# A change to a kernel

A Trainium2 kernel in raw Bass. Each change is traced through the code before it is run; then its result is given, and at the end why.

## The inputs

From the reference program:

~~~python
kernel_name = 'mk_gnn_resnorm_d4_gnn_r8_548fa7'
~~~

The reference program's inputs, by name, type and shape:

~~~text
x: float32 [6250, 128]
src: int32 [106250]
dst: int32 [106250]
edge_type_4: int32 [106250]
L0_gnn_W_proj: float32 [128, 128]
L0_gnn_a_src: float32 [1, 4, 32]
L0_gnn_a_tgt: float32 [1, 4, 32]
L0_gnn_bias: float32 [128]
L1_gnn_W_msg: float32 [128, 128]
L1_gnn_W_self: float32 [128, 128]
L1_gnn_b_self: float32 [128]
L1_gnn_gamma: float32 [128]
L1_gnn_beta: float32 [128]
L2_gnn_w_i: float32 [128]
L2_gnn_w_j: float32 [128]
L3_gnn_weight: float32 [5, 128, 128]
L3_gnn_bias: float32 [5, 128]
~~~

## The kernel

This version passes the check below. Parts that the changes do not touch are left out, as marked.

~~~python
import numpy as np
from contextlib import ExitStack
import concourse.bass as bass
from concourse import mybir
FP = mybir.dt.float32
BF = mybir.dt.bfloat16
I32 = mybir.dt.int32
ALU = mybir.AluOpType
ACT = mybir.ActivationFunctionType
AXX = mybir.AxisListType.X
RMAX = bass.bass_isa.ReduceOp.max
ds = bass.ds
P = 128
N = 6250
E = 106250
D = 128
H = 4
DR = 1 + 3 * H
DH = D // H
R = 4
NB = -(-N // P)
NP = NB * P
LAST = N - (NB - 1) * P
U = 8
RING = 4
K = -(-E // (P * U * RING)) * U * RING
GROUPS = K // U
# ... lines 28 to 32 left out
TG = -(-K // P)
KP = TG * P
W = 96
GP = P // U
WIDE = NP + W
FAR = 32768
BIG_F = 3.38e38
# ... lines 40 to 46 left out
HALF = 4 * P
class Chain:
    def __init__(self, eng, sem, start=0):
        self.eng, self.sem, self.start, self.n = eng, sem, start, 0
    def step(self, ins):
        self.n += 1
        ins.then_inc(self.sem, 1)
        self.eng.wait_ge(self.sem, self.start + self.n)
class Node:
    def __init__(self, sem, name):
        self.sums_ready = sem(f"{name}_n_sums")
        self.turned = sem(f"{name}_n_turned")
        self.taken = sem(f"{name}_n_taken")
        self.x_in, self.x_used = sem(f"{name}_n_xin"), sem(f"{name}_n_xused")
        self.chain, self.part_chain = sem(f"{name}_n_chain"), sem(f"{name}_n_pchain")
        self.root_in, self.root_out = sem(f"{name}_n_rin"), sem(f"{name}_n_rout")
        self.inverted, self.scaled = sem(f"{name}_n_inv"), sem(f"{name}_n_scaled")
        self.rows_ready, self.stored = sem(f"{name}_n_rows"), sem(f"{name}_n_stored")
        self.rows_turned, self.copied = sem(f"{name}_n_rturned"), sem(f"{name}_n_copied")
        self.multiplied, self.kept = sem(f"{name}_n_mult"), sem(f"{name}_n_kept")
        self.parts, self.parts_out = sem(f"{name}_n_parts"), sem(f"{name}_n_pout")
def per(ap, n):
    return ap.unsqueeze(len(ap.shape)).to_broadcast([*ap.shape, n])
def times(ap, n):
    return ap.unsqueeze(1).to_broadcast([ap.shape[0], n, *ap.shape[1:]])
def build(nc, x, xT, src, dst, etype, w_proj, a_src, a_tgt, bias0, w_msgT, w_selfT, b_self,
# ... lines 73 to 75 left out
    with ctx:
        def sb(name, shape, dt=FP):
            return ctx.enter_context(nc.sbuf_tensor(name, shape, dt))
        def sem(name):
            return nc.alloc_semaphore(name=name)
# ... lines 81 to 87 left out
        T0W = dram("target_terms0", (NP + W, 3 * H), BF)
# ... lines 89 to 93 left out
        T0 = dram("table0", (NP, D + H))
# ... lines 95 to 102 left out
        XBUF = sb("XBUF", [P, WIDE])
        X = XBUF[:, 0:NP].rearrange("p (b f) -> p b f", f=D)
        BIG = sb("BIG", [P, H * WIDE])
# ... lines 106 to 120 left out
        RELROW = sb("RELROW", [P, KP])
# ... lines 122 to 141 left out
        IDENT = sb("IDENT", [P, P])
# ... lines 143 to 147 left out
        SC = sb("SC", [P, 16])
# ... lines 149 to 158 left out
        ZERO = sb("ZERO", [P, P])
        G = sb("G", [P, RING, U, D + H])
# ... lines 161 to 168 left out
        GW = sb("GW", [P, 2, U, D])
        GF = G[:].rearrange("p r u f -> p (r u f)")
        SA, SX, YS, SD = (GF[:, i * 2 * HALF:(i + 1) * 2 * HALF].rearrange("p (q n) -> p q n", q=2) for i in range(4))
        SD = SD[0:DR]
        GWF = GW[:].rearrange("p q u f -> p (q u f)")
        YW = GWF[:, 0:8 * (D + H)].rearrange("p (u f) -> p u f", f=D + H)
        WS = GWF[:, 8 * (D + H):8 * (D + H) + 5 * D]
        WB = PROD[:]
        ROWT, PENT = PROD[:, 0:KP], PROD[:, KP:2 * KP]
        ST = sb("ST", [P, NB, 2 * H])
        BN6 = sb("BN6", [P, 2, 4, 6])
        SM = sb("SM", [P, 2, 4, 8])
        PS = [ctx.enter_context(nc.psum_tensor(f"PS{i}", [P, 512], FP)) for i in range(8)]
# ... lines 182 to 188 left out
        def half(turn, b):
            return turn * 2 + b, 4 - b, turn * 7 + 4 * b, turn * 7 * P + HALF * b
        def passes(eng):
# ... lines 192 to 198 stand in the diff
                              for i in range(5, 9))
            flat = lambda y: y.rearrange("p g e -> p (g e)")
            MK = BIG[:, 9 * KP:9 * KP + KP // 2].bitcast(BF).rearrange("p (g e) -> p g e", e=P)
            LB = BIG[:, 9 * KP + KP // 2:10 * KP].bitcast(BF).rearrange("p (g e) -> p g e", e=P)
            idx3 = BIG[:, 10 * KP:11 * KP].bitcast(I32)
            bmin = sb("bmin", [P, TG])
            gmin = sb("gmin", [TG, GP])
            gexp = sb("gexp", [TG, P])
            bm = sb("bm", [P, TG])
            order_i = sb("order_i", [TG, GP], I32)
            order = sb("order", [TG, GP])
# ... lines 210 to 213 left out
            iotas, red_in, red_out = sem("iotas"), sem("red_in"), sem("red_out")
            ident_ready, rows_ready, turned = sem("ident_ready"), sem("rows_ready"), sem("turned")
            base_ready, mask_ready, stored = sem("base_ready"), sem("mask_ready"), sem("stored")
# ... lines 217 to 223 stand in the diff
                    for to, of in ((DSTP[1:1 + E], dst), (SRCP[0:E], src), (TYPP[0:E], etype)):
                        sp.dma_start(to.rearrange("(a b) -> a b", b=850),
                                     of.rearrange("(a b) -> a b", b=850)).then_inc(padded, 16)
# ... lines 227 to 233 left out
                    for to, of in ((Rd, DSTP[1:]), (Rp, DSTP[0:KP * P]), (Rs, SRCP), (Rt, TYPP)):
                        sp.dma_start(to, lay(of)).then_inc(rows_in, 16)
                    sp.wait_ge(base_ready, 1)
                    sp.dma_start(BASED.rearrange("(g i) -> g i", i=GP), gmin[:]).then_inc(stored, 16)
# ... lines 238 to 241 left out
                    sp.wait_ge(mask_ready, 1)
                    sp.dma_start(MASKD.rearrange("(g p e) -> p g e", p=P, e=P), MK[:]).then_inc(stored, 16)
                    sp.wait_ge(idx3_ready, 1)
                    sp.dma_start(IDX3D, idx3).then_inc(stored, 16)
                    sp.wait_ge(base_in, 16)
# ... lines 247 to 264 stand in the diff
                    g.memset(neg[:], -1)
                    g.memset(zero, 0)
                    g.drain().then_inc(pads, 1)
# ... lines 268 to 271 left out
                    g.iota(PART[:], [[1, 1]], base=0, channel_multiplier=1,
                           allow_small_or_imprecise_dtypes=True)
                    g.iota(order_i[:], [[1, GP]], base=1, channel_multiplier=GP)
# ... lines 275 to 280 stand in the diff
                    v.memset(EPS[:], LN_EPS)
                    v.memset(ONE[:], 1.0)
                    v.memset(BASE[:], 0)
                    dve.wait_ge(iotas, 1)
                    v.tensor_scalar(IDENT[:], IOTA[:], ipart, None, ALU.is_equal).then_inc(ident_ready, 1)
# ... lines 286 to 288 left out
                    ch.step(v.tensor_scalar(order[:], order[:], float(2 * P), -4.0 * P, ALU.mult, ALU.add))
                    ch.step(v.tensor_scalar(order[:], order[:], float(2 * P * CHUNKS), None, ALU.min))
                    v.memset(XBUF[:, N:WIDE], 0.0)
                    v.memset(ZERO[:], 0.0).then_inc(zeroed, 1)
                    dve.wait_ge(x_in, 48)
# ... lines 294 to 311 stand in the diff
                    ch.step(v.tensor_reduce(SC[0:TG, 4:5], order[:], AXX, ALU.max))
# ... lines 313 to 332 stand in the diff
                            ins = v.tensor_copy(to[:, g0 * P:g1 * P], PS[2 * n + h][:, 0:(g1 - g0) * P])
                    ch.step(ins)
# ... lines 335 to 337 left out
                    dve.wait_ge(red_out, 1)
                    v.tensor_scalar(SC[:, 8:9], SC[:, 5:6], float(W), None, ALU.is_ge)
# ... lines 340 to 342 left out
                    ch.step(v.tensor_copy(FLAG[:, 0:2], SC[:, 5:7]))
                    ch.step(v.tensor_scalar(FLAG[:, 0:1], FLAG[:, 0:1], 5, None, ALU.logical_shift_right))
# ... lines 345 to 426 stand in the diff
                    v.tensor_reduce(SC[:, 14:15], ST[:, :, 0:H], XY, ALU.min)
# ... lines 428 to 435 stand in the diff
                    ch.step(v.tensor_tensor(SC[:, 1:2], SC[:, 1:2], SC[:, 0:1], ALU.add))
                    is_wide(ch, SC[:, 1:2], FLAG[:, 2:3])
                    ch.step(v.scalar_tensor_tensor(SHIFT0[:], SC[:, 0:1], SLOPE0, SC[:, 0:1], ALU.mult, ALU.max))
                    ch.step(v.tensor_scalar(NSHIFT0[:], SHIFT0[:], -1.0, None, ALU.mult))
                    ch.step(v.scalar_tensor_tensor(SC[:, 2:3], SC[:, 3:4], SLOPE0, SC[:, 3:4], ALU.mult, ALU.max))
                    ch.step(v.tensor_tensor(SC[:, 2:3], SHIFT0[:], SC[:, 2:3], ALU.subtract))
# ... lines 442 to 447 stand in the diff
            a.copy(IC[:], rows[:, 0:AHEAD]).then_inc(ready, RING)
        def next_indices(act, rows, pss, turn, b, rows_used, ready):
            k = act.snap(turn * AHEAD + (b * U + AHEAD), min_val=AHEAD, max_val=K + AHEAD - U)
            act.wait_ge(rows_used, number(pss, turn, b) + 1)
            a.copy(IC[:, b * U:(b + 1) * U], rows[:, ds(k, U)]).then_inc(ready, 1)
# ... lines 453 to 469 left out
        def place_windows(ch):
            v.tensor_scalar(BASE[:], BASE0[:], SHIFT[0:1, 0:1], float(NP), ALU.add, ALU.min)
            v.tensor_scalar(ROWT, RELROW[:], SHIFT[:, 0:1], -1.0, ALU.subtract, ALU.max)
            ch.step(v.tensor_scalar(REL[:], REL0[:], SHIFT[:, 0:1], None, ALU.subtract))
            v.tensor_scalar(ROWB[:], ROWT, 255.0, None, ALU.min)
            v.tensor_scalar(PEN[:], REL[:], 0.0, GONE, ALU.is_lt, ALU.mult)
            ch.step(v.tensor_scalar(PENT, REL[:], float(W), GONE, ALU.is_ge, ALU.mult))
            v.tensor_scalar(SHIFT[:], SHIFT[:], float(W), None, ALU.add)
            ch.step(v.tensor_tensor(PEN[:], PEN[:], PENT, ALU.add))
            pass_wait(ch.eng)
        def select(q, k):
            return v.tensor_tensor(SEL[:, q], times(IOTAP, U), per(REL[:, ds(k, U)], W), ALU.is_equal)
# ... lines 482 to 485 left out
        def window(eng, reg):
            return eng.snap(reg, min_val=0, max_val=NP)
        def add_window(dve, w, q, sum_chain, before, den_chain=None):
# ... lines 489 to 499 left out
        def load_turn(sp, reg, pss, turn, table, n, placed_rows, terms, row_in, win_in):
            for b in range(RING):
                at = sp.snap(turn * RING + (b + 1), min_val=1, max_val=GROUPS)
# ... lines 503 to 541 left out
        def start_acts(act, S):
            act.sem_inc(S.rows_ready, 1)
            act.sem_inc(S.copied, 1)
        def start_pe(pe, S):
            pe.sem_inc(S.turned, 1)
# ... lines 547 to 550 left out
        def copy_sums(act, S, n, blk, nb, with_den):
            act.wait_ge(S.turned, n + 1)
# ... lines 553 to 556 left out
        def turn_sums(pe, S, n, nb, with_den):
            pe.wait_ge(S.sums_ready, n + 1)
            pe.wait_ge(S.taken, n + 1)
            if not with_den:
                pe.wait_ge(S.kept, n + 1)
# ... lines 562 to 566 left out
            last.then_inc(S.turned, 1)
# ... lines 568 to 589 left out
        def write_rows(act, S, n, blk, nb, to, stored):
# ... lines 591 to 597 left out
            ins.then_inc(S.rows_ready, 1)
            act.wait_ge(S.rows_ready, n + 2)
            a.copy(to[:, ds(blk, nb), :], rows(NSX, nb))
        def turn_rows(pe, S, n, nb):
            pe.wait_ge(S.rows_ready, n + 2)
# ... lines 603 to 606 left out
        def copy_turned(act, S, n, nb):
            act.wait_ge(S.rows_turned, n + 2)
            act.wait_ge(S.multiplied, n + 1)
            a.copy(NST[:, 0:nb * P], PS[6][:, 0:nb * P]).then_inc(S.copied, 1)
        def load_x(sp, S, n, blk):
            sp.wait_ge(S.x_used, n + 1)
            pass_wait(sp)
            sp.dma_start(rows(XIN, 2), x[ds(blk * P, 2 * P), :].rearrange("(b p) f -> p b f", p=P)).then_inc(S.x_in, 16)
        def mix_neighbours(dve, S, n, blk, nb):
# ... lines 616 to 619 left out
            dve.wait_ge(S.turned, n + 2)
            v.tensor_copy(DEG[:, ds(blk, nb)], den[:, :, 0])
            dve.wait_ge(S.rows_ready, n + 1)
# ... lines 623 to 628 left out
            dve.wait_ge(S.x_in, n * 16 + 16)
# ... lines 630 to 634 left out
        def store_rows1(act, S, blk, nb):
            act.dma_start(T1.rearrange("(b p) f -> p b f", p=P)[:, ds(blk, nb), :], rows(NSX, nb)).then_inc(S.stored, 16)
        def self_term(pe, S, n, nb):
            pe.wait_ge(S.copied, n + 2)
            pe.wait_ge(S.kept, n + 1)
# ... lines 640 to 643 left out
        def keep_self(act, S, n, blk, nb):
            act.wait_ge(S.multiplied, n + 2)
            a.copy(HS[:, ds(blk, nb), :], rows(PS[7], nb)).then_inc(S.kept, 1)
        def messages(pe, S, n, nb):
# ... lines 648 to 651 left out
            last.then_inc(S.turned, 1)
# ... lines 653 to 684 left out
        def keep_scores(dve, S, n, blk, nb):
            ch = Chain(dve, S.part_chain, n * 5)
            both = PS[7][:, 0:2 * nb].rearrange("p (b f) -> p b f", f=2)
# ... lines 688 to 753 left out
                def _(dve):
                    with dve.If(is_general(dve)):
                        with dve.Fori(0, NODE_TURNS) as turn:
                            for b in range(2):
                                i, nb, blk, col = half(turn, b)
                                dve.wait_ge(stored[b], turn * 16 + 16)
                                v.tensor_tensor(YW[:, 4 * b:4 * b + nb, 0:D], XB[:, ds(blk, nb), :],
                                                per(RDEN[:, ds(blk, nb)], D), ALU.mult).then_inc(made, 1)
                    dve.nop()
# ... lines 763 to 769 left out
        def edges0():
            ic_ready, opened, sel_ready, pe_done = sem("e0_ic"), sem("e0_opened"), sem("e0_sel"), sem("e0_pe")
# ... lines 772 to 844 left out
                def _(pool):
                    gather_rows(pool, T0, D + H, ic_ready, opened, gathered, rows_used, 0)
# ... lines 847 to 980 left out
        def again0():
            red_in, red_out, guard_in, guard_out = sem("a0_red_in"), sem("a0_red_out"), sem("a0_gin"), sem("a0_gout")
# ... lines 983 to 986 left out
                def _(sp):
                    with sp.If(out_of_order(sp, 5)):
                        with sp.Fori(0, CHUNKS) as n:
                            load_x(sp, S, n, n * 2)
                        sp.wait_ge(S.x_in, 16 * CHUNKS)
                    sp.nop()
# ... lines 993 to 1011 left out
                def _(pool):
                    with pool.If(out_of_order(pool, 5)):
                        pool.wait_ge(red_in, 1)
                        g.partition_all_reduce(SC[:, 1:2], SC[:, 0:1], P, RMAX).then_inc(red_out, 1)
                    pool.nop()
                @block.tensor
                def _(pe):
                    with pe.If(out_of_order(pe, 5)):
                        start_pe(pe, S)
                        with pe.Fori(0, CHUNKS) as n:
                            turn_sums(pe, S, n, 2, True)
                            turn_rows(pe, S, n, 2)
                            self_term(pe, S, n, 2)
                    pe.nop()
# ... lines 1026 to 1042 left out
        def rest0():
# ... lines 1044 to 1049 left out
                def _(sp):
                    whole = NB - 1 - LEFT
                    sp.dma_start(XIN[0:LAST, whole * P:(whole + 1) * P], x[(NB - 1) * P:N]).then_inc(tail, 16)
                    sp.dma_start(rows(XIN, whole),
                                 x[LEFT * P:(NB - 1) * P].rearrange("(b p) f -> p b f", p=P)).then_inc(S.x_in, 16)
                    sp.wait_ge(tail, 16)
# ... lines 1056 to 1068 left out
                def _(pe):
                    start_pe(pe, S)
                    turn_sums(pe, S, 0, NB - LEFT, True)
                    pe.wait_ge(tri_ready, 1)
                    pe.wait_ge(deg_ready, 1)
                    t.matmul(PS[0][:, 0:NB], TRI, DEG[:], start=True, stop=True)
                    t.matmul(PS[1][:, 0:NB], ONE[:], DEG[:], start=True, stop=True).then_inc(counted, 1)
                    turn_rows(pe, S, 0, NB - LEFT)
                    self_term(pe, S, 0, NB - LEFT)
# ... lines 1078 to 1097 left out
        def edges1():
            ic_ready, opened, sel_ready, pe_done = sem("e1_ic"), sem("e1_opened"), sem("e1_sel"), sem("e1_pe")
# ... lines 1100 to 1152 left out
                def _(pool):
                    gather_rows(pool, T1, D, ic_ready, opened, gathered, pe_done, 2)
# ... lines 1155 to 1237 left out
        def again1():
# ... lines 1239 to 1241 left out
                def _(sp):
                    with sp.If(out_of_order(sp, 4)):
                        sp.sem_inc(S.stored, 16)
                        sp.sem_inc(S.parts_out, 16)
                        with sp.Fori(0, CHUNKS) as n:
                            store_rows2(sp, S, n, n * 2, 2)
                        sp.wait_ge(S.stored, 16 * CHUNKS + 16)
                        sp.wait_ge(S.parts_out, 16 * CHUNKS + 16)
                    sp.nop()
# ... lines 1251 to 1262 left out
                def _(pe):
                    with pe.If(out_of_order(pe, 4)):
                        start_pe(pe, S)
                        with pe.Fori(0, CHUNKS) as n:
                            messages(pe, S, n, 2)
                            turn_rows(pe, S, n, 2)
                            scores(pe, S, n, 2)
                    pe.nop()
                @block.vector
                def _(dve):
                    with dve.If(out_of_order(dve, 4)):
                        start_dve(dve, S)
                        dve.sem_inc(S.kept, 1)
                        with dve.Fori(0, CHUNKS) as n:
                            mix_messages(dve, S, n, n * 2, 2)
                            scales(dve, S, n * 2 + 2, n, 2)
                            keep_scores(dve, S, n, n * 2, 2)
                    dve.nop()
        def rest1():
            chain, red_in, red_out = sem("r1_chain"), sem("r1_redin"), sem("r1_redout")
# ... lines 1283 to 1286 left out
                def _(sp):
                    sp.sem_inc(S.stored, 16)
                    sp.sem_inc(S.parts_out, 16)
                    store_rows2(sp, S, 0, LEFT, nb)
                    sp.wait_ge(S.stored, 32)
                    sp.wait_ge(S.parts_out, 32)
                @block.scalar
                def _(act):
                    start_acts(act, S)
                    copy_sums(act, S, 0, LEFT, nb, False)
                    root(act, S, 1, nb)
                    root(act, S, 2, nb)
                    write_rows(act, S, 0, LEFT, nb, XB, True)
                    copy_turned(act, S, 0, nb)
                @block.tensor
                def _(pe):
                    start_pe(pe, S)
                    messages(pe, S, 0, nb)
                    turn_rows(pe, S, 0, nb)
                    scores(pe, S, 0, nb)
                @block.gpsimd
                def _(pool):
                    pool.wait_ge(red_in, 1)
                    g.partition_all_reduce(SC[:, 8:10], SC[:, 0:2], P, RMAX).then_inc(red_out, 1)
# ... lines 1311 to 1337 left out
        def exact0():
            arrived, read, chain, run_chain = sem("x0_arrived"), sem("x0_read"), sem("x0_chain"), sem("x0_run")
            ic_ready, gathered, turned, done = sem("x0_ic"), sem("x0_gathered"), sem("x0_turned"), sem("x0_done")
# ... lines 1341 to 1361 left out
                def _(act):
                    with act.If(act.value_load(FLAG[0:1, 2:3], min_val=0, max_val=1) > 0):
                        with act.Fori(0, K) as tile:
                            act.wait_ge(read, tile + 1)
                            a.copy(IC[:, 0:1], SRC[:, ds(tile, 1)]).then_inc(ic_ready, 1)
                    act.nop()
                @block.gpsimd
                def _(pool):
                    with pool.If(pool.value_load(FLAG[0:1, 2:3], min_val=0, max_val=1) > 0):
                        with pool.Fori(0, K) as tile:
                            pool.wait_ge(ic_ready, tile + 1)
                            pool.sem_inc(started, 1)
                            pool.indirect_dma_start(
                                out=G[:, 0, 0, :], out_offset=None, in_=T0,
                                in_offset=bass.IndirectOffsetOnAxis(ap=IC[:, 0:1], axis=0)).then_inc(gathered, 16)
                    pool.nop()
# ... lines 1378 to 1423 left out
        def exact2():
            arrived, read, chain, go = sem("x2_arrived"), sem("x2_read"), sem("x2_chain"), sem("x2_go")
            all_done, stored, back, shifts = sem("x2_all"), sem("x2_stored"), sem("x2_back"), sem("x2_shifts")
            ve, kept = sem("x2_ve"), sem("x2_kept")
# ... lines 1428 to 1490 left out
        def exact3():
            arrived, read, chain, go = sem("x3_arrived"), sem("x3_read"), sem("x3_chain"), sem("x3_go")
            ic_ready, gathered, turned, started = sem("x3_ic"), sem("x3_gathered"), sem("x3_turned"), sem("x3_started")
            col_ready, col_done, taken = sem("x3_col"), sem("x3_coldone"), sem("x3_taken")
            all_done, to_store, kept, listed = sem("x3_all"), sem("x3_to"), sem("x3_kept"), sem("x3_listed")
# ... lines 1496 to 1568 left out
        def edges2v_wide():
            ic_ready, opened, hot_ready, pe_done = sem("ev_ic"), sem("ev_opened"), sem("ev_hot"), sem("ev_pe")
# ... lines 1571 to 1578 left out
            with nc.Block() as block:
                @block.sync
                def _(sp):
                    with sp.If(sp.value_load(FLAG[0:1, 3:4], min_val=0, max_val=1) > 0):
                        reg = sp.alloc_register("ev_sp_base")
                        with sp.Fori(0, passes(sp)) as pss:
                            store_places(sp, placed, pss, row_out)
                            with sp.Fori(0, LAPS) as turn:
                                for b in range(RING):
# ... lines 1588 to 1590 left out
                                    at = group_of(sp, turn, b)
# ... lines 1592 to 1605 left out
                def _(pool):
                    with pool.If(pool.value_load(FLAG[0:1, 3:4], min_val=0, max_val=1) > 0):
                        gather_rows(pool, V2, 2, ic_ready, opened, gathered, rows_used, 0)
# ... lines 1609 to 1672 left out
        def edges2v_near():
# ... lines 1674 to 1687 left out
            at = 3 * WIDE
# ... lines 1689 to 1698 left out
            with nc.Block() as block:
                @block.sync
                def _(sp):
                    with sp.If(near(sp)):
                        reg = sp.alloc_register("en_sp_base")
                        sp.dma_start(LOB[:, 0, :], LOD[0:L].unsqueeze(0).to_broadcast([P, L])).then_inc(lo_in[0], 16)
                        with sp.Fori(0, passes(sp)) as pss:
                            store_places(sp, placed, pss, row_out)
                            with sp.Fori(0, LAPS) as turn:
                                for b in range(RING):
# ... lines 1709 to 1716 left out
                                    at = group_of(sp, turn, b)
# ... lines 1718 to 1853 left out
        def edges2():
            ic_ready, opened, sel_ready, pe_done = sem("e2_ic"), sem("e2_opened"), sem("e2_sel"), sem("e2_pe")
# ... lines 1856 to 1862 left out
                def _(sp):
                    with sp.If(is_general(sp)):
                        load_weights3(sp, w_in)
                        sp.wait_ge(w_in, 48)
                    sp.nop()
# ... lines 1868 to 1879 left out
                def _(pool):
                    with pool.If(is_general(pool)):
                        gather_rows(pool, T2, D, ic_ready, opened, gathered, pe_done, 2)
                    pool.nop()
# ... lines 1884 to 1938 left out
        def layer2():
# ... lines 1940 to 1949 left out
            own_ready, own_taken, sel_ready, pe_done = sem("y_own"), sem("y_taken"), sem("y_sel"), sem("y_pe")
# ... lines 1951 to 1957 left out
            C = D + 2
            PICK = PROD[:, U * C:U * C + U * NB].rearrange("p (u n) -> p u n", u=U)
            at = 3 * WIDE
# ... lines 1961 to 1967 left out
            at = U * C + U * NB
# ... lines 1969 to 1999 left out
            def sp_group(sp, turn, b):
                at = turn * RING + b
# ... lines 2002 to 2010 left out
            def sp_sums(sp, reg, first, end, keep0):
                with sp.Fori(first, end) as lap:
                    for h in range(2):
                        turn = lap * 2 + h
                        for b in range(RING):
# ... lines 2016 to 2023 left out
                            at = group_of(sp, turn, b)
# ... lines 2025 to 2135 left out
                def _(pool):
                    with pool.If(is_streamed(pool)):
                        gather_turns(pool, 0, PICKED // RING, T2, D)
                        gather_turns(pool, PICKED // RING, LAPS, T2C, C)
                    pool.nop()
# ... lines 2141 to 2342 left out
                def _(sp):
                    with sp.If(is_general(sp)):
                        sp.sem_inc(S.stored, 32)
                        with sp.Fori(0, CHUNKS) as n:
                            store_rows3(sp, S, n, n * 2, 2)
                        sp.wait_ge(S.stored, 32 * CHUNKS + 32)
                    sp.nop()
                @block.scalar
                def _(act):
                    with act.If(is_general(act)):
                        start_acts(act, S)
                        with act.Fori(0, CHUNKS) as n:
                            copy_sums(act, S, n, n * 2, 2, False)
                            root(act, S, n + 1, 2)
                            write_rows(act, S, n, n * 2, 2, X, False)
                            copy_turned(act, S, n, 2)
                    act.nop()
                @block.tensor
                def _(pe):
                    with pe.If(is_general(pe)):
                        start_pe(pe, S)
                        with pe.Fori(0, CHUNKS) as n:
                            turn_sums(pe, S, n, 2, False)
                            turn_rows(pe, S, n, 2)
                            relations(pe, S, n, 2)
                    pe.nop()
# ... lines 2369 to 2378 left out
        def rest2():
# ... lines 2380 to 2382 left out
            with nc.Block() as block:
                @block.sync
                def _(sp):
                    sp.dma_start(IDX3, IDX3D).then_inc(idx_in, 16)
                    sp.sem_inc(S.stored, 32)
                    store_rows3(sp, S, 0, LEFT, nb)
                    sp.wait_ge(S.stored, 32 + 16 * nb)
                    sp.wait_ge(idx_in, 16)
                @block.scalar
                def _(act):
                    start_acts(act, S)
                    copy_sums(act, S, 0, LEFT, nb, False)
                    root(act, S, 1, nb)
                    write_rows(act, S, 0, LEFT, nb, X, False)
                    copy_turned(act, S, 0, nb)
                @block.tensor
                def _(pe):
                    start_pe(pe, S)
                    turn_sums(pe, S, 0, nb, False)
                    turn_rows(pe, S, 0, nb)
                    relations(pe, S, 0, nb)
                @block.vector
                def _(dve):
                    start_dve(dve, S)
                    dve.sem_inc(S.kept, 1)
                    mix_weighted(dve, S, 0, LEFT, nb)
                    scales(dve, S, 1, 0, nb)
                    keep_relations(dve, S, 0, LEFT, nb)
        def edges3():
            ic_ready, turned, scanned = sem("e3_ic"), sem("e3_turned"), sem("e3_scanned")
# ... lines 2413 to 2421 left out
            with nc.Block() as block:
                @block.scalar
                def _(act):
                    first_indices(IDX3, ic_ready)
                    act.sem_inc(copied, 2)
                    with act.Fori(0, LAPS) as turn:
                        for b in range(RING):
                            i, q = turn * RING + b, 1 - b % 2
                            k = act.snap(turn * AHEAD + (b * U + AHEAD), min_val=AHEAD, max_val=K + AHEAD - U)
                            act.wait_ge(turned, i + 1)
                            a.copy(IC[:, b * U:(b + 1) * U], IDX3[:, ds(k, U)]).then_inc(ic_ready, 1)
# ... lines 2433 to 2435 left out
                            a.copy(RB[:, q, 4:8, :], PS[5 + 2 * q][:].rearrange("p (u f) -> p u f", u=4)).then_inc(copied, 1)
# ... lines 2437 to 2439 left out
                    a.copy(RB[:, 1, 4:8, :], PS[7][:].rearrange("p (u f) -> p u f", u=4)).then_inc(copied, 1)
                @block.gpsimd
                def _(pool):
                    with pool.Fori(0, LAPS) as turn:
                        for b in range(RING):
                            pool.wait_ge(ic_ready, turn * RING + b + 1)
                            pass_wait(pool)
                            gather_group(pool, T3, D, b, gathered)
# ... lines 2448 to 2471 left out
                def _(pe):
                    pe.sem_inc(back, 1)
                    with pe.Fori(0, LAPS) as turn:
                        for b in range(RING):
# ... lines 2476 to 2481 left out
                            last.then_inc(turned, 1)
# ... lines 2483 to 2489 left out
                def _(dve):
# ... lines 2491 to 2494 left out
                    with dve.Fori(0, LAPS) as turn:
                        for b in range(RING):
                            i, q = turn * RING + b, b % 2
                            dve.wait_ge(turned, i + 1)
# ... lines 2499 to 2508 left out
        def rows(ap, nb):
            return ap[:, 0:nb * P].rearrange("p (b f) -> p b f", f=D)
        def finish():
# ... lines 2512 to 2517 left out
            with nc.Block() as block:
                @block.gpsimd
                def _(pool):
                    for blk in range(NB):
                        pool.indirect_dma_start(out=AGG[:, blk, :], out_offset=None, in_=RUNS,
                                                in_offset=bass.IndirectOffsetOnAxis(ap=ENDI[:, blk:blk + 1], axis=0)
                                                ).then_inc(got[blk // 4], 16)
                def scale_part(dve, c, b0, b1):
                    dve.wait_ge(root_out, c + 1)
                    v.reciprocal(MO[:, b0:b1, 2], MO[:, b0:b1, 2]).then_inc(inverted, 1)
# ... lines 2528 to 2531 left out
                def _(dve):
                    ch = Chain(dve, chain)
                    for c, b0, b1 in parts:
                        A, Y = AGG[:, b0:b1, :], X[:, b0:b1, :]
                        dve.wait_ge(got[c], 16 * (b1 - b0))
# ... lines 2537 to 2539 left out
                        for blk in range(b0, b1):
                            ins = v.bn_stats(B6[:, blk, :], X[:, blk, :])
                        ch.step(ins)
                        for blk in range(b0, b1):
# ... lines 2544 to 2549 left out
                def _(act):
                    for c, b0, b1 in parts:
                        act.wait_ge(root_in, c + 1)
                        a.activation(MO[:, b0:b1, 2], MO[:, b0:b1, 5], ACT.Sqrt, bias=EPS[:]).then_inc(root_out, 1)
                        if c:
                            act.wait_ge(scaled, c)
                            _, p0, p1 = parts[c - 1]
                            for blk in range(p0, p1):
# ... lines 2558 to 2561 left out
                    _, p0, p1 = parts[-1]
                    for blk in range(p0, p1):
# ... lines 2564 to 2567 left out
                def _(sp):
                    for c, b0, b1 in parts:
                        sp.wait_ge(written, c + 1)
                        if b1 < NB:
                            sp.dma_start(out[b0 * P:b1 * P].rearrange("(b p) f -> p b f", p=P),
                                         X[:, b0:b1, :]).then_inc(stored, 16)
                        else:
                            if b1 - 1 > b0:
                                sp.dma_start(out[b0 * P:(NB - 1) * P].rearrange("(b p) f -> p b f", p=P),
                                             X[:, b0:NB - 1, :]).then_inc(stored, 16)
# ... lines 2578 to 2584 stand in the diff
            nc.clear_and_free_semaphores(nc.allocated_since(before))
            nc.all_engine_barrier()
def kernel(x, src, dst, edge_type_4, L0_gnn_W_proj, L0_gnn_a_src, L0_gnn_a_tgt, L0_gnn_bias, L1_gnn_W_msg,
# ... lines 2588 to 2593 left out
    arrays = {
        "x": x, "xT": x.T, "src": src, "dst": dst, "etype": edge_type_4, "w_proj": L0_gnn_W_proj,
        "a_src": row(L0_gnn_a_src), "a_tgt": row(L0_gnn_a_tgt), "bias0": row(L0_gnn_bias),
        "w_msgT": np.asarray(L1_gnn_W_msg).T, "w_selfT": np.asarray(L1_gnn_W_self).T, "b_self": row(L1_gnn_b_self),
        "gamma": row(L1_gnn_gamma), "beta": row(L1_gnn_beta), "w_i": row(L2_gnn_w_i).T, "w_j": row(L2_gnn_w_j).T,
# ... lines 2599 to 2604 left out
    args["out"] = nc.dram_tensor("out", (N, D), FP, kind="ExternalOutput").ap()
    build(nc, **args)
    return run_bass_kernel_spmd(nc, [arrays], core_ids=[0]).results[0]["out"]
~~~

## The check

Each version is built for the chip and then run in the instruction-level simulator with its race detector on. The run must end, and the outputs must be finite and agree with the reference within bounds. A version can fail by a data race, a semaphore race, a deadlock, NaN or inf, wrong values, a read of memory that it has not written, or a refusal by the build. The simulator fills memory that was never written with NaN and refuses most reads of bytes that still belong to an earlier tile.

## Change 1, to the kernel above

~~~diff
--- before.py
+++ after.py
@@ -192,7 +192,7 @@
             return eng.value_load(FLAG[0:1, 0:1], min_val=1, max_val=NP // W + 1)
         def tiles_of(eng, turn, b):
             return eng.snap(turn * (U * RING) + b * U, min_val=0, max_val=K - U)
-        def edge_lists():
+        def lists_and_table():
             tiles = lambda i: BIG[:, i * KP:(i + 1) * KP].rearrange("p (g e) -> p g e", e=P)
             Fd, Fp, Fs, Ft, F1 = (tiles(i) for i in range(5))
             Rd, Rp, Rs, Rt = (BIG[:, i * KP:(i + 1) * KP].bitcast(I32).rearrange("p (g e) -> p g e", e=P)
@@ -217,7 +217,22 @@
             base_in, chain, idx3_ready = sem("base_in"), sem("list_chain"), sem("idx3_ready")
             lo_ready, min_ready, min_turned = sem("lo_ready"), sem("min_ready"), sem("min_turned")
             ipart = SC[:, 0:1]
+            converted = sem("list_converted")
             x_in, heads, zeroed = sem("list_x_in"), sem("list_heads"), sem("list_zeroed")
+            weights_ready, based = sem("list_weights"), sem("list_based")
+            features_in, zero_out = sem("list_features"), sem("list_zero_out")
+            pe_done, rows_done, kept = sem("t0_pe"), sem("t0_rows"), sem("t0_kept")
+            table_out = [sem(f"t0_stored{q}") for q in range(4)]
+            spread_in, spread_out = sem("t0_red_in"), sem("t0_red_out")
+            parts_ready, parts_out = sem("t0_parts"), sem("t0_parts_out")
+            rows = T0.rearrange("(b p) f -> p b f", p=P)
+            part_rows = T0W[0:NP].rearrange("(b p) f -> p b f", p=P)
+            TPART = GWF[:, 1200:1200 + NB * 6].bitcast(BF).rearrange("p (b r h) -> p b r h", r=3, h=H)
+            TREST = GWF[:, 1600:1600 + NB * H].rearrange("p (b h) -> p b h", h=H)
+            ROW0 = GF[:, 20 * (D + H):32 * (D + H)].rearrange("p (q u f) -> p q u f", q=4, u=3)
+            chunks = [(c, c * 3, min(NB, c * 3 + 3)) for c in range(-(-NB // 3))]
+            quarters = {3: (0, 12), 7: (12, 24), 11: (24, 36), len(chunks) - 1: (36, NB)}
+            FIRST_CHUNKS = 3
             with nc.Block() as block:
                 @block.sync
                 def _(sp):
@@ -247,18 +262,37 @@
                     sp.wait_ge(stored, 64)
                     sp.dma_start(LOD[GROUPS * U * P:(GROUPS + 1) * U * P].unsqueeze(0),
                                  LOD[0:U * P].unsqueeze(0)).then_inc(stored, 16)
+                    for n, c in enumerate(quarters):
+                        p0, p1 = quarters[c]
+                        sp.wait_ge(parts_ready, n + 1)
+                        sp.dma_start(part_rows[:, p0:p1, :],
+                                     TPART[:, p0:p1].rearrange("p b r h -> p b (r h)")).then_inc(parts_out, 16)
                     sp.wait_ge(stored, 80)
+                    sp.wait_ge(parts_out, 64)
                 @block.scalar
                 def _(act):
                     act.dma_start(WS[:, 0:D], w_proj).then_inc(x_in, 16)
                     act.dma_start(SX[:, 0, 0:D], a_src.to_broadcast([P, D])).then_inc(x_in, 16)
                     act.dma_start(SX[:, 0, D:2 * D], a_tgt.to_broadcast([P, D])).then_inc(x_in, 16)
-                    act.wait_ge(x_in, 48)
                     act.wait_ge(rows_in, 64)
-                    act.dma_start(XBUF[:, 0:N], xT).then_inc(x_in, 16)
+                    act.dma_start(XBUF[:, 0:N], xT).then_inc(features_in, 16)
+                    a.copy(Fs, Rs).then_inc(converted, 1)
+                    a.copy(Ft, Rt).then_inc(converted, 1)
+                    a.copy(Fp, Rp).then_inc(converted, 1)
                     act.wait_ge(zeroed, 1)
-                    act.dma_start(T0W[NP:NP + W, :], ZERO[0:W, 0:6].bitcast(BF)).then_inc(x_in, 16)
-                    act.wait_ge(x_in, 80)
+                    act.dma_start(T0W[NP:NP + W, :], ZERO[0:W, 0:6].bitcast(BF)).then_inc(zero_out, 16)
+                    for c, b0, b1 in chunks:
+                        both = PS[6 + c % 2][:, 0:(b1 - b0) * (D + 8)].rearrange("p (b f) -> p b f", f=D + 8)
+                        act.wait_ge(pe_done, c + 1)
+                        if c >= 4:
+                            act.wait_ge(table_out[c % 4], 16 * (c // 4))
+                        a.copy(ROW0[:, c % 4, 0:b1 - b0, :], both[:, :, 0:D + H]).then_inc(rows_done, 1)
+                        a.copy(ST[:, b0:b1, :], both[:, :, D:D + 8]).then_inc(kept, 1)
+                        act.wait_ge(rows_done, c + 1)
+                        act.dma_start(rows[:, b0:b1, :], ROW0[:, c % 4, 0:b1 - b0, :]).then_inc(table_out[c % 4], 16)
+                    for q in range(4):
+                        act.wait_ge(table_out[q], 16 * len(chunks[q::4]))
+                    act.wait_ge(zero_out, 16)
                 @block.gpsimd
                 def _(pool):
                     g.memset(far, FAR)
@@ -275,6 +309,8 @@
                     g.drain().then_inc(iotas, 1)
                     pool.wait_ge(red_in, 1)
                     g.partition_all_reduce(SC[:, 5:8], SC[:, 2:5], P, RMAX).then_inc(red_out, 1)
+                    pool.wait_ge(spread_in, 1)
+                    g.partition_all_reduce(SC[:, 8:12], SC[:, 0:4], P, RMAX).then_inc(spread_out, 1)
                 @block.vector
                 def _(dve):
                     ch = Chain(dve, chain)
@@ -294,18 +330,17 @@
                     v.tensor_tensor(YS[:, 0, 0:D], WS[:, 0:D], SX[:, 0, 0:D], ALU.mult).then_inc(heads, 1)
                     v.tensor_tensor(YS[:, 0, D:2 * D], WS[:, 0:D], SX[:, 0, D:2 * D], ALU.mult).then_inc(heads, 1)
                     dve.wait_ge(heads, 2)
-                    v.tensor_reduce(WS[:, D:D + 8], YS[:, 0, 0:2 * D].rearrange("p (h d) -> p h d", d=DH), AXX, ALU.add)
+                    v.tensor_reduce(WS[:, D:D + 8], YS[:, 0, 0:2 * D].rearrange("p (h d) -> p h d", d=DH), AXX,
+                                    ALU.add).then_inc(weights_ready, 1)
                     dve.wait_ge(rows_in, 64)
-                    v.tensor_copy(Fd, Rd)
-                    v.tensor_copy(Fp, Rp)
-                    v.tensor_copy(Fs, Rs)
-                    ch.step(v.tensor_copy(Ft, Rt))
+                    ch.step(v.tensor_copy(Fd, Rd))
                     ch.step(v.tensor_reduce(bmin[:], Fd, AXX, ALU.min))
                     dve.sem_inc(min_ready, 1)
+                    dve.wait_ge(converted, 1)
                     ch.step(v.tensor_scalar(Rs, Rs, P - 1, None, ALU.bitwise_and))
                     v.tensor_copy(LB, Rs).then_inc(lo_ready, 1)
                     dve.wait_ge(min_turned, 1)
-                    ch.step(v.tensor_reduce(gmin[:], PS[6][0:TG, 0:P].rearrange("g (i u) -> g i u", u=U), AXX, ALU.min))
+                    ch.step(v.tensor_reduce(gmin[:], PS[6][0:TG, 384:384 + P].rearrange("g (i u) -> g i u", u=U), AXX, ALU.min))
                     ch.step(v.tensor_scalar(gmin[:], gmin[:], float(NP - W), None, ALU.min))
                     dve.sem_inc(base_ready, 1)
                     ch.step(v.tensor_tensor(order[:], order[:], gmin[:], ALU.subtract))
@@ -313,20 +348,22 @@
                     ch.step(v.tensor_copy(gexp[:].rearrange("g (i u) -> g i u", u=U), per(gmin[:], U)))
                     dve.sem_inc(min_ready, 1)
                     dve.wait_ge(min_turned, 2)
-                    ch.step(v.tensor_copy(bm[:], PS[7][:, 0:TG]))
+                    ch.step(v.tensor_copy(bm[:], PS[7][:, 384:384 + TG]))
+                    dve.sem_inc(based, 1)
+                    v.tensor_tensor(RELROW[:].rearrange("p (g e) -> p g e", e=P), Fd, per(bm[:], P), ALU.subtract)
+                    dve.wait_ge(converted, 3)
+                    ch.step(v.scalar_tensor_tensor(Ft, Ft, float(NP), Fs, ALU.mult, ALU.add))
+                    dve.sem_inc(rows_ready, 1)
+                    ch.step(v.tensor_tensor(F1, Fp, Fd, ALU.not_equal))
+                    ch.step(v.tensor_scalar(F1, F1, -2.0, 1.0, ALU.mult, ALU.add))
+                    ch.step(v.tensor_scalar(MK[:], F1, BIG_F, None, ALU.mult))
+                    dve.sem_inc(mask_ready, 1)
                     ch.step(v.scalar_tensor_tensor(F1, Fd, float(N), Fd, ALU.is_lt, ALU.mult))
                     ch.step(v.tensor_tensor(F1, F1, per(bm[:], P), ALU.subtract))
                     ch.step(v.tensor_reduce(SC[:, 2:3], flat(F1), AXX, ALU.max))
                     ch.step(v.tensor_tensor(F1, Fp, Fd, ALU.subtract))
                     ch.step(v.tensor_reduce(SC[:, 3:4], flat(F1), AXX, ALU.max))
                     dve.sem_inc(red_in, 1)
-                    ch.step(v.tensor_tensor(F1, Fp, Fd, ALU.not_equal))
-                    v.tensor_tensor(RELROW[:].rearrange("p (g e) -> p g e", e=P), Fd, per(bm[:], P), ALU.subtract)
-                    ch.step(v.scalar_tensor_tensor(Ft, Ft, float(NP), Fs, ALU.mult, ALU.add))
-                    dve.sem_inc(rows_ready, 1)
-                    ch.step(v.tensor_scalar(F1, F1, -2.0, 1.0, ALU.mult, ALU.add))
-                    ch.step(v.tensor_scalar(MK[:], F1, BIG_F, None, ALU.mult))
-                    dve.sem_inc(mask_ready, 1)
                     for n, to in enumerate((REL0, SRC, idx3)):
                         for h, (g0, g1) in enumerate(((0, 4), (4, TG))):
                             dve.wait_ge(turned, 2 * n + h + 1)
@@ -345,82 +382,16 @@
                     ch.step(v.tensor_scalar(FLAG[:, 0:1], FLAG[:, 0:1], 171, None, ALU.mult))
                     ch.step(v.tensor_scalar(FLAG[:, 0:1], FLAG[:, 0:1], 9, None, ALU.logical_shift_right))
                     ch.step(v.tensor_scalar(FLAG[:, 0:1], FLAG[:, 0:1], 1, None, ALU.add))
-                @block.tensor
-                def _(pe):
-                    pe.wait_ge(ident_ready, 1)
-                    pe.wait_ge(min_ready, 1)
-                    t.transpose(PS[6][0:TG, 0:P], bmin[:], IDENT[:]).then_inc(min_turned, 1)
-                    pe.wait_ge(min_ready, 2)
-                    t.transpose(PS[7][:, 0:TG], gexp[:], IDENT[0:TG, 0:TG]).then_inc(min_turned, 1)
-                    pe.wait_ge(rows_ready, 1)
-                    for n, lst in enumerate((RELROW[:].rearrange("p (g e) -> p g e", e=P), Fs, Ft)):
-                        for h, (g0, g1) in enumerate(((0, 4), (4, TG))):
-                            for i in range(g0, g1):
-                                last = t.transpose(PS[2 * n + h][:, (i - g0) * P:(i - g0 + 1) * P],
-                                                   lst[:, i, :], IDENT[:])
-                            last.then_inc(turned, 1)
-        def table0():
-            pe_done, rows_done, kept = sem("t0_pe"), sem("t0_rows"), sem("t0_kept")
-            stored = [sem(f"t0_stored{q}") for q in range(4)]
-            red_in, red_out, chain = sem("t0_red_in"), sem("t0_red_out"), sem("t0_chain")
-            parts_ready, parts_out = sem("t0_parts"), sem("t0_parts_out")
-            rows = T0.rearrange("(b p) f -> p b f", p=P)
-            part_rows = T0W[0:NP].rearrange("(b p) f -> p b f", p=P)
-            TPART = GWF[:, 1200:1200 + NB * 6].bitcast(BF).rearrange("p (b r h) -> p b r h", r=3, h=H)
-            TREST = GWF[:, 1600:1600 + NB * H].rearrange("p (b h) -> p b h", h=H)
-            ROW0 = GF[:, 20 * (D + H):32 * (D + H)].rearrange("p (q u f) -> p q u f", q=4, u=3)
-            chunks = [(c, c * 3, min(NB, c * 3 + 3)) for c in range(-(-NB // 3))]
-            quarters = {3: (0, 12), 7: (12, 24), 11: (24, 36), len(chunks) - 1: (36, NB)}
-            with nc.Block() as block:
-                @block.sync
-                def _(sp):
-                    n = 0
-                    for c, b0, b1 in chunks:
-                        sp.wait_ge(rows_done, c + 1)
-                        sp.dma_start(rows[:, b0:b1, :], ROW0[:, c % 4, 0:b1 - b0, :]).then_inc(stored[c % 4], 16)
-                        if c in quarters:
-                            p0, p1 = quarters[c]
-                            n += 1
-                            sp.wait_ge(parts_ready, n)
-                            sp.dma_start(part_rows[:, p0:p1, :],
-                                         TPART[:, p0:p1].rearrange("p b r h -> p b (r h)")).then_inc(parts_out, 16)
-                    sp.wait_ge(parts_out, 64)
-                    for q in range(4):
-                        sp.wait_ge(stored[q], 16 * len(chunks[q::4]))
-                @block.tensor
-                def _(pe):
-                    for c, b0, b1 in chunks:
-                        if c >= 4:
-                            pe.wait_ge(kept, c - 3)
-                        for blk in range(b0, b1):
-                            at = (blk - b0) * (D + 8)
-                            last = t.matmul(PS[c % 4][:, at:at + D + 8], XBUF[:, blk * P:(blk + 1) * P], WS[:, 0:D + 8],
-                                            start=True, stop=True)
-                        last.then_inc(pe_done, 1)
-                @block.gpsimd
-                def _(pool):
-                    pool.wait_ge(red_in, 1)
-                    g.partition_all_reduce(SC[:, 8:12], SC[:, 0:4], P, RMAX).then_inc(red_out, 1)
-                @block.vector
-                def _(dve):
-                    ch = Chain(dve, chain)
-                    for c, b0, b1 in chunks:
-                        both = PS[c % 4][:, 0:(b1 - b0) * (D + 8)].rearrange("p (b f) -> p b f", f=D + 8)
-                        dve.wait_ge(pe_done, c + 1)
-                        if c >= 4:
-                            dve.wait_ge(stored[c % 4], 16 * (c // 4))
-                        v.tensor_copy(ROW0[:, c % 4, 0:b1 - b0, :], both[:, :, 0:D + H]).then_inc(rows_done, 1)
-                        v.tensor_copy(ST[:, b0:b1, :], both[:, :, D:D + 8]).then_inc(kept, 1)
-                        if c in quarters:
-                            p0, p1 = quarters[c]
-                            T, PT, RT = ST[:, p0:p1, H:8], TPART[:, p0:p1], TREST[:, p0:p1]
-                            dve.wait_ge(kept, c + 1)
-                            ch.step(v.tensor_copy(PT[:, :, 0, :], T))
-                            ch.step(v.tensor_tensor(RT, T, PT[:, :, 0, :], ALU.subtract))
-                            ch.step(v.tensor_copy(PT[:, :, 1, :], RT))
-                            ch.step(v.tensor_tensor(RT, RT, PT[:, :, 1, :], ALU.subtract))
-                            ch.step(v.tensor_copy(PT[:, :, 2, :], RT))
-                            dve.sem_inc(parts_ready, 1)
+                    for c in quarters:
+                        p0, p1 = quarters[c]
+                        T, PT, RT = ST[:, p0:p1, H:8], TPART[:, p0:p1], TREST[:, p0:p1]
+                        dve.wait_ge(kept, c + 1)
+                        ch.step(v.tensor_copy(PT[:, :, 0, :], T))
+                        ch.step(v.tensor_tensor(RT, T, PT[:, :, 0, :], ALU.subtract))
+                        ch.step(v.tensor_copy(PT[:, :, 1, :], RT))
+                        ch.step(v.tensor_tensor(RT, RT, PT[:, :, 1, :], ALU.subtract))
+                        ch.step(v.tensor_copy(PT[:, :, 2, :], RT))
+                        dve.sem_inc(parts_ready, 1)
                     XY = mybir.AxisListType.XY
                     v.tensor_reduce(SC[:, 12:13], ST[:, :, 0:H], XY, ALU.max)
                     v.tensor_reduce(SC[:, 13:14], ST[:, :, H:8], XY, ALU.max)
@@ -428,8 +399,8 @@
                     ch.step(v.tensor_reduce(SC[:, 15:16], ST[:, :, H:8], XY, ALU.min))
                     v.tensor_copy(SC[:, 0:2], SC[:, 12:14])
                     ch.step(v.tensor_scalar(SC[:, 2:4], SC[:, 14:16], -1.0, None, ALU.mult))
-                    dve.sem_inc(red_in, 1)
-                    dve.wait_ge(red_out, 1)
+                    dve.sem_inc(spread_in, 1)
+                    dve.wait_ge(spread_out, 1)
                     ch.step(v.tensor_tensor(SC[:, 0:1], SC[:, 8:9], SC[:, 9:10], ALU.add))
                     ch.step(v.tensor_tensor(SC[:, 1:2], SC[:, 10:11], SC[:, 11:12], ALU.add))
                     ch.step(v.tensor_scalar(SC[:, 3:4], SC[:, 1:2], -1.0, None, ALU.mult))
@@ -442,6 +413,35 @@
                     ch.step(v.tensor_scalar(SC[:, 2:3], SC[:, 2:3], CLEAR, None, ALU.is_gt))
                     ch.step(v.tensor_copy(FLAG[:, 5:6], SC[:, 2:3]))
                     ch.step(v.tensor_tensor(FLAG[:, 5:6], FLAG[:, 5:6], FLAG[:, 4:5], ALU.max))
+                @block.tensor
+                def _(pe):
+                    pe.wait_ge(ident_ready, 1)
+                    pe.wait_ge(min_ready, 1)
+                    t.transpose(PS[6][0:TG, 384:384 + P], bmin[:], IDENT[:]).then_inc(min_turned, 1)
+                    pe.wait_ge(min_ready, 2)
+                    t.transpose(PS[7][:, 384:384 + TG], gexp[:], IDENT[0:TG, 0:TG]).then_inc(min_turned, 1)
+                    def table_chunk(c, b0, b1):
+                        if c >= 2:
+                            pe.wait_ge(kept, c - 1)
+                        for blk in range(b0, b1):
+                            at = (blk - b0) * (D + 8)
+                            done = t.matmul(PS[6 + c % 2][:, at:at + D + 8], XBUF[:, blk * P:(blk + 1) * P],
+                                            WS[:, 0:D + 8], start=True, stop=True)
+                        done.then_inc(pe_done, 1)
+                    pe.wait_ge(based, 1)
+                    pe.wait_ge(weights_ready, 1)
+                    pe.wait_ge(features_in, 16)
+                    for chunk in chunks[:FIRST_CHUNKS]:
+                        table_chunk(*chunk)
+                    pe.wait_ge(rows_ready, 1)
+                    for n, lst in enumerate((RELROW[:].rearrange("p (g e) -> p g e", e=P), Fs, Ft)):
+                        for h, (g0, g1) in enumerate(((0, 4), (4, TG))):
+                            for i in range(g0, g1):
+                                last = t.transpose(PS[2 * n + h][:, (i - g0) * P:(i - g0 + 1) * P],
+                                                   lst[:, i, :], IDENT[:])
+                            last.then_inc(turned, 1)
+                    for chunk in chunks[FIRST_CHUNKS:]:
+                        table_chunk(*chunk)
         def number(pss, turn, b):
             return (pss * LAPS + turn) * RING + b
         def first_indices(rows, ready):
@@ -2578,7 +2578,7 @@
                                 sp.wait_ge(stored, 16 * c + 16)
                             sp.dma_start(out[(NB - 1) * P:N], X[0:LAST, NB - 1, :]).then_inc(stored, 16)
                     sp.wait_ge(stored, 16 * len(parts) + (16 if (NB - 1) % 4 else 0))
-        for stage in (edge_lists, table0, exact0, edges0, again0, rest0, edges1, again1, rest1, exact2, edges2v_wide,
+        for stage in (lists_and_table, exact0, edges0, again0, rest0, edges1, again1, rest1, exact2, edges2v_wide,
                       edges2v_near, scale_rows, edges2, layer2, again2, rest2, edges3, exact3, finish):
             before = nc.snapshot_sems()
             stage()
~~~

### Trace

**Step 1. Inventory, in diff order.**
- Name: `edge_lists` becomes `lists_and_table`.
- Declarations: adds `converted`, `weights_ready`, `based`, `features_in`, `zero_out`, `pe_done`, `rows_done`, `kept`, `table_out[4]`, `spread_in/out`, `parts_ready/out`; views `rows`, `part_rows`, `TPART`, `TREST`, `ROW0`.
- Sync: issues four `T0W` quarter stores and waits `parts_out` 64.
- Scalar: drops its own `x_in` waits, loads `XBUF` on `features_in`, converts `Fs`, `Ft`, `Fp`, evacuates PS[6]/PS[7] into `ROW0` and `ST`, and stores `T0`.
- Pool: a second all-reduce, into `SC[:, 8:12]`.
- Vector: `weights_ready`; only `Fd` converted; the `gmin` and `bm` reads move to column 384; `RELROW`, `Ft` and `MK` work moves earlier; the split of `ST` and the spread reductions are appended.
- Tensor: transposes at column 384, three table chunks, six batches of list transposes, fourteen more chunks.
- Block `table0` and its barrier go.

**Step 2. Sizes.** N=6250 gives NB=49 and NP=6272. K=832, TG=7, KP=896. `chunks` has 17 entries; chunk 16 is blocks 48 to 49. `quarters` keys are 3, 7, 11, 16. A full chunk fills 3*136=408 fp32 columns of a 512-column bank.

**Step 3. Does a table chunk overwrite the transposed minima?** Columns 0:408 overlap 384:512. The PS[6] minima are read by `ch.step(v.tensor_reduce(gmin[:], PS[6]...` and PS[7] by `ch.step(v.tensor_copy(bm[:], PS[7][:, 384:384 + TG]))`. Only then comes `dve.sem_inc(based, 1)`, and chunk 0 sits behind `pe.wait_ge(based, 1)`. Columns 384:512 hold 128 values and 384:391 hold 7, both inside the bank. No overlap in time remains.

**Step 4. PSUM ring of two.** Chunks 0 and 1 go to PS[6] and PS[7]. Chunk 2 waits `kept` 1, meaning chunk 0 was read. Chunk 9 waits 8, so chunks 0 to 7 are read, and its bank PS[7] last held chunk 7. Chunk 16 waits 15, releasing chunk 14's bank. `kept` rides on the second of two reads; the first precedes it on ScalarE, whose queue the Trainium skill (PSUM page) calls strict FIFO. PE writes one bank while ScalarE reads the other. The list transposes use PS[0] to PS[5] only, read by VectorE after `turned`. No bank has two engines in it at once.

**Step 5. ROW0 ring of four.** Chunk 4 waits `table_out[0]` 16, chunk 8 waits 32, chunk 16 waits 64: every store issued on that slot before. Each slot has one DMA outstanding, so partial counts cannot mix. The store follows `act.wait_ge(rows_done, c + 1)`, so it reads finished bytes. Final counts are 16*5 for q=0 and 16*4 for the others: 17 stores.

**Step 6. Do the table buffers alias live list buffers?** `ROW0` is GF columns 2640:4224. `SX[:, 0, 0:256]` is 1024:1280 and `YS[:, 0, 0:256]` is 2048:2304. In GWF, `WS[:, 0:136]` is 1056:1192, `TPART` 1200:1494 and `TREST` 1600:1796. These are disjoint, so PE may keep reading `WS` while the split runs. BIG is not touched by the table. The definitions of `far` and `zero` are left out; no judgement rests on them.

**Step 7. Inputs of the matmul.** `XBUF[:, 0:N]` arrives by `features_in` 16, waited by PE. Columns 6250:6272, read by chunk 16, come from `v.memset(XBUF[:, N:WIDE], 0.0)`, ahead of the `weights_ready` instruction on the same FIFO VectorE queue. `WS[:, 0:D]` came in under `x_in`; VectorE waits 48 before it reads `WS` and then signals `weights_ready`. The removed ScalarE wait for 48 is thereby covered, since `x_in` now totals exactly 48. The `XBUF` and zero-row loads have their own semaphores and are both awaited.

**Step 8. Conversions moved to ScalarE.** Both engines wait `rows_in` 64. VectorE changes `Rs` in place; could that precede the conversion? `dve.wait_ge(converted, 1)` stands before it, and the first increment is the `Fs` copy. `Ft` and `Fp` are first read after `converted` 3. ScalarE reads int32 and writes fp32 in SBUF; its compute is FP32, and node numbers, type numbers and the pad 32768 lie far below 2^24. The Trainium skill states no ban on an integer ScalarE input.

**Step 9. Reordered VectorE work.** The `Ft` combination is chained before `rows_ready`, and `RELROW` is issued before it on the same queue. `F1` first holds the not-equal flag, then 1 or -1, then feeds `MK`; every step is chained. After that `F1` is overwritten for the two maxima, again chained. `mask_ready` follows the finished `MK`, and the store reads `MK` alone (BIG tile 9, first half), not `F1` (tile 4). PE reads `RELROW`, `Fs` and `Ft`, which nothing printed rewrites afterwards.

**Step 10. SC without the barrier.** The first all-reduce reads 2:5 and writes 5:8; VectorE waits `red_out` before going on. `SC[:, 8:9]` receives a flag from an unchained instruction, with chained ones behind it. Could the second all-reduce into 8:12 collide? It needs `spread_in`, raised after many later waited VectorE instructions, so that write and its users are complete. `ipart`, at SC column 0, is first overwritten at `v.tensor_copy(SC[:, 0:2], SC[:, 12:14])`, with many chained steps between it and its `IDENT` use. Its source, an unchained `tensor_reduce` to 12:13, has the chained 15:16 reduction behind it and is safe. `FLAG[:, 4:5]` is written by left-out lines; the printed chained steps lie between.

**Step 11. ST and the parts.** For quarter 3 VectorE waits `kept` 4, covering blocks 0:12; for quarter 16 it waits 17, covering 36:49. The full reductions follow 17. Each split step is chained before `parts_ready`. SP's four stores wait 1 to 4, then total 64.

**Step 12. Is there a waiting cycle?** PE's chunks 0 to 2 need `based`, `weights_ready`, `features_in` and `kept` 1. ScalarE reaches its chunk loop needing `rows_in`, `zeroed` and `pe_done`, with the three conversions already issued. VectorE's `rows_ready` needs `converted` 3, which does not need PE's table chunks. After the lists PE runs chunks 3 to 16 against ScalarE. VectorE waits `turned`, then `red_out`, then `kept`, and PE issues the transposes before the chunks that raise `kept` past 3. SP's printed waits before the parts need only list signals. No cycle appears.

**Step 13. Names and build rules.** `stored` remains the list semaphore and the table array is `table_out`. `rows` is a local view, and no call `rows(...)` occurs in this stage's printed lines. Pool touches SBUF only. Each matmul is 136 columns inside one bank. Printed declarations come to 34 semaphores, below the 256 on the core, of which some are reserved. No SBUF tensor is added.

**Step 14. Weighing.** No fault was found. The riskiest new access is chunks 0 and 1 overwriting the minima at columns 384 on in PS[6]/PS[7], closed by `pe.wait_ge(based, 1)`; next is the in-place change of `Rs`, closed by `dve.wait_ge(converted, 1)`. Residual doubt lies in the left-out lines and in the builder's view of the integer copy. The forecast is a pass.

Verdict before the run: it passes the check (chance of passing: 88 in 100).

### Result

The version passed the check.

## Why change 1 passed

A near version failed with a semaphore race:

~~~text
SemaphoreRace: Activation (I-97) increments semaphore 120:list_x_in from 48 to 64 and is not ordered after DVE (I-239)'s wait for it >= 48, which can be met by Activation (I-93) (incremented it to 16), Activation (I-94) (incremented it to 32), Activation (I-95) (incremented it to 48) and also by Activation (I-94) (incremented it to 32), Activation (I-95) (incremented it to 48) and this update: on hardware the wait may pass after either.
~~~

From that version to this one:

~~~diff
--- before.py
+++ after.py
@@ -221,4 +221,5 @@
             x_in, heads, zeroed = sem("list_x_in"), sem("list_heads"), sem("list_zeroed")
             weights_ready, based = sem("list_weights"), sem("list_based")
+            features_in, zero_out = sem("list_features"), sem("list_zero_out")
             pe_done, rows_done, kept = sem("t0_pe"), sem("t0_rows"), sem("t0_kept")
             table_out = [sem(f"t0_stored{q}") for q in range(4)]
@@ -275,10 +276,10 @@
                     act.dma_start(SX[:, 0, D:2 * D], a_tgt.to_broadcast([P, D])).then_inc(x_in, 16)
                     act.wait_ge(rows_in, 64)
-                    act.dma_start(XBUF[:, 0:N], xT).then_inc(x_in, 16)
+                    act.dma_start(XBUF[:, 0:N], xT).then_inc(features_in, 16)
                     a.copy(Fs, Rs).then_inc(converted, 1)
                     a.copy(Ft, Rt).then_inc(converted, 1)
                     a.copy(Fp, Rp).then_inc(converted, 1)
                     act.wait_ge(zeroed, 1)
-                    act.dma_start(T0W[NP:NP + W, :], ZERO[0:W, 0:6].bitcast(BF)).then_inc(x_in, 16)
+                    act.dma_start(T0W[NP:NP + W, :], ZERO[0:W, 0:6].bitcast(BF)).then_inc(zero_out, 16)
                     for c, b0, b1 in chunks:
                         both = PS[6 + c % 2][:, 0:(b1 - b0) * (D + 8)].rearrange("p (b f) -> p b f", f=D + 8)
@@ -292,4 +293,5 @@
                     for q in range(4):
                         act.wait_ge(table_out[q], 16 * len(chunks[q::4]))
+                    act.wait_ge(zero_out, 16)
                 @block.gpsimd
                 def _(pool):
@@ -429,5 +431,5 @@
                     pe.wait_ge(based, 1)
                     pe.wait_ge(weights_ready, 1)
-                    pe.wait_ge(x_in, 80)
+                    pe.wait_ge(features_in, 16)
                     for chunk in chunks[:FIRST_CHUNKS]:
                         table_chunk(*chunk)
~~~

The place where the near version broke was `x_in`. The kernel before the change held the large feature load back with `act.wait_ge(x_in, 48)`. The change drops that wait and keeps only `act.wait_ge(rows_in, 64)` before the load. In the near version `XBUF[:, 0:N]` still incremented `x_in`, while VectorE waits `dve.wait_ge(x_in, 48)` before it reads `WS` and `SX`.

The message names that pair. Activation I-97 takes `list_x_in` from 48 to 64 and is not ordered after DVE I-239's wait; with the ScalarE wait for 48 gone, it is not ordered after the three increments that the wait counted either. I-94, I-95 and I-97 could therefore meet that wait without I-93.

In the passing version the feature load uses `.then_inc(features_in, 16)` and the zero rows use `.then_inc(zero_out, 16)`. The printed increments of `x_in` are then only the three small loads, 3*16 = 48, so 48 needs all three in full. PE waits `features_in` 16, and ScalarE ends on `zero_out` 16.

The rule comes from the message: a wait must not be one that different increments can meet. The Trainium skill's DMA page supports it: transfers in flight that share a semaphore can fill each other's count, and one issuing queue does not complete in order. Harm from the near version on a chip is not run. By that page VectorE could read `WS` or `SX` before it has landed.

The trace in hindsight. The forecast was right. Step 7 decided it: "`x_in` now totals exactly 48", with separate semaphores for the feature and zero-row loads. It did not say that a fourth increment could stand in for one of the first three, and step 14 named other accesses as riskiest.



Recounted: 17 chunks; 408 columns per full chunk; `table_out` ends at 80, 64, 64, 64; `ROW0` is 2640:4224; `TPART` ends at 1494 and `TREST` at 1796.

Steps 6, 10 and 12 touch left-out lines. The pass settles in the simulator the doubt over the int32 ScalarE copy and over the left-out lines, not on a chip.

To carry over. When a wait that held back a later DMA is removed, check whether that DMA increments a semaphore on which another engine waits for a smaller count. If it does, and the DMA is ordered neither after that wait nor after the increments that the wait counts, that wait can be met without one of the transfers it was meant to cover.
